# A change to a kernel

A Trainium2 kernel in raw Bass. Each change is traced through the code before it is run; then its result is given, and at the end why.

## The inputs

From the reference program:

~~~python
kernel_name = 'mk_gnn_ffn_d1_gnn_r32_958f5f'
~~~

The reference program's inputs, by name, type and shape:

~~~text
x: float32 [3125, 256]
src: int32 [50000]
dst: int32 [50000]
edge_attr_5: float32 [50000, 5]
node_type_19: int32 [3125]
L0_gnn_Wk: float32 [19, 256, 192]
L0_gnn_bk: float32 [19, 192]
L0_gnn_Wq: float32 [19, 256, 192]
L0_gnn_bq: float32 [19, 192]
L0_gnn_Wv: float32 [19, 256, 192]
L0_gnn_bv: float32 [19, 192]
L0_gnn_Wa: float32 [19, 512, 256]
L0_gnn_ba: float32 [19, 256]
L0_gnn_gamma: float32 [19, 256]
L0_gnn_beta: float32 [19, 256]
L0_gnn_w_time: float32 [32]
L0_gnn_b_time: float32 [32]
L0_ffn_gate_w: float32 [256, 16]
L0_ffn_gate_b: float32 [16]
L0_ffn_w1: float32 [16, 256, 512]
L0_ffn_b1: float32 [16, 512]
L0_ffn_w2: float32 [16, 512, 256]
L0_ffn_b2: float32 [16, 256]
L0_ffn_gamma: float32 [256]
L0_ffn_beta: float32 [256]
~~~

## The kernel

This version passes the check below. Parts that the changes do not touch are left out, as marked.

~~~python
from contextlib import ExitStack
import concourse.bass as bass
from concourse import mybir
P = 128
F32 = mybir.dt.float32
BF16 = mybir.dt.bfloat16
I32 = mybir.dt.int32
ALU = mybir.AluOpType
ACT = mybir.ActivationFunctionType
AX_X = mybir.AxisListType.X
RMAX = bass.bass_isa.ReduceOp.max
NODES = 3125
EDGES = 50000
TILES = -(-NODES // P)
TYPES = 19
IN = 256
KC = IN // P
PROJ = 192
TD = 32
HEADS = 4
DK = 56
HD = HEADS * DK
HEAD_SCALE = 1.0 / 56.0 ** 0.5
EPS = 1e-5
WCOLS = 2 * PROJ + DK
ROW = 2 * HD
EXPERTS = 16
FF = 512
FC = FF // P
EC = 400
HG = 20
C = 4
BLOCKS = 2 * TILES
WIN = 8
WCOL = WIN * C
GMAX = -(-(2 * EDGES // C + BLOCKS + 4 * WIN) // 16) * 16
UNITS = EC // 4
PAD_SLOT = 1.3e7
ROUND = 1.5 * 2.0 ** 23
TWO_PI = 6.283185307179586
PEN = -1e30
MINIT = -1e20
SUMW = HEADS * (DK + 1)
PVW = SUMW + TD
PAY = 5
PCOL = 2 * C
PW = 3 * TD
AHEAD = WIN // 2 + 2
RING = 4
TPG = 5
NG = TILES // TPG
HALF = TPG * P // 2
EW = KC * FF + FC * IN + FC
class Chain:
    def __init__(self, eng, sem):
        self.eng, self.sem, self.base, self.n = eng, sem, 0, 0
    def mark(self, ins):
        ins.then_inc(self.sem, 1)
        self.n += 1
    def wait(self, n=None):
        self.eng.wait_ge(self.sem, self.base + (self.n if n is None else n))
    def link(self, ins):
        self.mark(ins)
        self.wait()
    def at(self, base):
        self.base, self.n = base, 0
def build(nc, cst, ids, attr, x, types, Wk, Wv, Wq, bk, bv, bq, Wa, ba, gb, wt, bt,
          gate_w, gate_b, ew, b2, fgb, out):
    with ExitStack() as ctx:
        def sb(name, shape, dt=F32):
            return ctx.enter_context(nc.sbuf_tensor(name, shape, dt))
        def sem(name):
            return ctx.enter_context(nc.semaphore(name))
        ell = nc.dram_tensor("ell", [GMAX * C * P, PAY], F32, kind="Internal").ap()
        kv = nc.dram_tensor("kv", [TILES * P + 1, ROW], F32, kind="Internal").ap()
# ... lines 76 to 87 left out
        acc_all = sb("acc", [P, BLOCKS, PVW])
        acc = acc_all[:, :, 0:SUMW].rearrange("p b (h d) -> p b h d", h=HEADS)
# ... lines 90 to 96 left out
        ARENA = 26600
        arena = sb("arena", [P, ARENA])
        class Arena:
            def __init__(self, at=0):
                self.at = at
            def take(self, *shape, dt=F32):
                n = 1
                for s in shape:
                    n *= s
                words = n if dt != BF16 else (n + 1) // 2
                v = arena[:, self.at:self.at + words]
                self.at += words
                assert self.at <= ARENA, self.at
                if dt != F32:
                    v = v.bitcast(dt)
                if len(shape) == 2:
                    v = v.rearrange("p (a b) -> p a b", a=shape[0])
                elif len(shape) == 3:
                    v = v.rearrange("p (a b c) -> p a b c", a=shape[0], b=shape[1])
                elif len(shape) == 4:
                    v = v.rearrange("p (a b c d) -> p a b c d", a=shape[0], b=shape[1], c=shape[2])
                return v
        bank = [ctx.enter_context(nc.psum_tensor(f"bank{i}", [P, 512], F32)) for i in range(8)]
        s1 = Arena()
# ... lines 121 to 151 left out
        chunks = s1.take(TILES)
        startf = s1.take(BLOCKS + 1)
        fillf = s1.take(4)
        at_hist = s1.at
# ... lines 156 to 160 left out
        at_q = s2.at
        q_rest = s2.take(KC, TYPES, PROJ - DK)
        xm = arena[:, at_q:at_q + TYPES * IN].rearrange("p (t k n) -> p t k n", t=TYPES, k=KC)
        b_kvq = s2.take(WCOLS)
        bq_rest = s2.take(PROJ - DK)
        xt = s2.take(KC, P)
        xtile = s2.take(2, IN)
# ... lines 168 to 170 left out
        typrow_i = typrow.bitcast(I32)
        s3 = Arena()
        payw = s3.take(RING * WCOL, PAY)
        payw_i = payw.bitcast(I32)
        emb = s3.take(2 * WCOL, 3, TD)
        piece = s3.take(P)
        piecet = s3.take(P)
        rnd = s3.take(2, C * PW)
        embw = s3.take(PCOL, 3, TD)
        embb = s3.take(PCOL, 3, TD)
        penal = s3.take(2 * WCOL)
        roundc = s3.take(1)
        idx = [s3.take(C, dt=I32) for _ in range(4)]
        rows = s3.take(4 * C, ROW)
        qe = s3.take(C, DK)
        prod = s3.take(C, HEADS, DK)
        att = [s3.take(C + 1, HEADS) for _ in range(2)]
        ex = [s3.take(C + 1, HEADS) for _ in range(2)]
        pv = [s3.take(C + 1, PVW) for _ in range(2)]
        pvh = [v[:, :, 0:SUMW].rearrange("p c (h d) -> p c h d", h=HEADS) for v in pv]
        wtb = s3.take(2, TD)
        s4 = Arena()
        w_out = s4.take(KC, TYPES, IN)
        at_b = s4.at
        w_low = s4.take(TYPES, IN)
        xm4 = arena[:, at_b:at_b + TYPES * IN].rearrange("p (t k n) -> p t k n", t=TYPES, k=KC)
        b_out = s4.take(IN)
        gb_sb = s4.take(2 * IN)
        xt4 = s4.take(KC, P)
        xtile4 = s4.take(2, IN)
        oh_type4 = s4.take(P)
        part = s4.take(2, HD)
        inv = s4.take(BLOCKS, HEADS)
        typrow4 = s4.take(TILES * P)
        typrow4_i = typrow4.bitcast(I32)
        xraw = arena[:, 0:TILES * IN].rearrange("p (t n) -> p t n", t=TILES)
        ln4 = s4.take(2, IN)
        xn2 = accflat[:, 0:TILES * IN].rearrange("p (t n) -> p t n", t=TILES)
        s5 = Arena()
        xn2t = s5.take(KC, TILES * P)
# ... lines 211 to 227 left out
        names = """s_con s_ids s_attr s_x s_wt s_w s_typ s_out s_dve s_ln s_sq s_zero s_oh s_hps s_hcp s_deg s_mdeg
            s_start s_rows s_copy s_oht s_pg s_slot s_hold s_fill s_kvz s_log s_xtile s_tp s_xt s_mask s_kmm s_kout
            s_kvw s_ohty s_payw s_idx s_gap s_ang s_dvw s_emb s_ex s_pe s_pvd s_dv3 s_pa0 s_pa1 s_g0 s_g1 s_g2 s_g3 s_pvc s_ptp s_ptc s_pang s_rnd s_pen s_e0
            s_pool3 s_sc0 s_sc1 s_agg s_init s_dvf s_dvs s_xn
            s_last s_w40 s_w41 s_w4m s_gb s_typ4 s_x4 s_tp4 s_xt4 s_m4 s_mm4 s_y4 s_oht4
            s_bn s_xraw s_gbp s_z4 s_x5 s_tp5 s_t5 s_w5 s_gps s_lg s_xn2 s_e5 s_e5d s_gst s_gtp
            s_gt s_b2p s_hp s_relu s_op s_acc5 s_we0 s_we1 s_o5 s_dv4 s_mo""".split()
        S = {n: sem(n) for n in names}
        s_pa, s_sc = ([S[f"{n}{i}"] for i in range(2)] for n in ("s_pa", "s_sc"))
        s_g = [S[f"s_g{i}"] for i in range(4)]
        s_we, s_w4 = [S["s_we0"], S["s_we1"]], [S["s_w40"], S["s_w41"]]
        block = ctx.enter_context(nc.Block())
        GROUPS = EC // HG
        def chunk_range(eng, b):
            lo = eng.value_load(start_i[0:1, bass.ds(b, 1)], min_val=0, max_val=GMAX - 64)
            hi = eng.value_load(start_i[0:1, bass.ds(b + 1, 1)], min_val=1, max_val=GMAX - 48)
            return lo, hi
        def chunk_total(eng):
            return eng.value_load(start_i[0:1, BLOCKS:BLOCKS + 1], min_val=BLOCKS, max_val=GMAX - 48)
        def flat(ap):
            return ap.rearrange("p o n -> p (o n)")
        @block.sync
        def _(sp):
# ... lines 251 to 255 left out
            for k in range(2):
                sp.dma_start(kv[0:1, HD * k:HD * k + HD], zero[0:1, 0:HD]).then_inc(S["s_kvz"], 16)
            for l in range(2):
                sp.wait_ge(S["s_start"], l + 1)
                lo = sp.value_load(fills_i[0:1, 2 * l:2 * l + 1], min_val=0, max_val=GMAX // 16 - 1)
                hi = sp.value_load(fills_i[0:1, 2 * l + 1:2 * l + 2], min_val=1, max_val=GMAX // 16)
                with sp.Fori(lo, hi, 1) as i:
                    sp.dma_start(ell_fill[bass.ds(i, 1), :, :].rearrange("o p w -> (o p) w"),
# ... lines 264 to 267 left out
            for k in range(KC):
                sp.dma_start(w_kvq[:, k, :, 0:PROJ], Wk[:, k, :, :]).then_inc(S["s_w"], 16)
                sp.dma_start(w_kvq[:, k, :, PROJ:2 * PROJ], Wv[:, k, :, :]).then_inc(S["s_w"], 16)
                sp.dma_start(w_kvq[:, k, :, 2 * PROJ:WCOLS], Wq[:, k, :, 0:DK]).then_inc(S["s_w"], 16)
                sp.dma_start(q_rest[:, k, :, :], Wq[:, k, :, DK:PROJ]).then_inc(S["s_w"], 16)
            sp.dma_start(b_kvq[0:TYPES, 0:PROJ], bk).then_inc(S["s_w"], 16)
            sp.dma_start(b_kvq[0:TYPES, PROJ:2 * PROJ], bv).then_inc(S["s_w"], 16)
            sp.dma_start(b_kvq[0:TYPES, 2 * PROJ:WCOLS], bq[:, 0:DK]).then_inc(S["s_w"], 16)
            sp.dma_start(bq_rest[0:TYPES, :], bq[:, DK:PROJ]).then_inc(S["s_w"], 16)
            sp.dma_start(typrow_i, types.to_broadcast([P, TILES * P])).then_inc(S["s_typ"], 16)
            with sp.Fori(0, TILES, 1) as t:
                row = sp.snap(t * P + 1)
                sp.wait_ge(S["s_kout"], 3 * t + 3)
                sp.dma_start(kv[bass.ds(row, P), :], kvt).then_inc(S["s_kvw"], 16)
            sp.wait_ge(S["s_kvw"], 16 * TILES)
            total = chunk_total(sp)
            sp.dma_start(wtb[:, 0, :], wt.to_broadcast([P, TD])).then_inc(S["s_wt"], 16)
            sp.dma_start(wtb[:, 1, :], bt.to_broadcast([P, TD])).then_inc(S["s_wt"], 16)
            def window(w, at):
                sp.dma_start(payw[:, at, :].rearrange("p (i c) w -> p i (c w)", c=C),
                             ell_win[w, :, :, :].rearrange("o p i w -> (o p) i w")).then_inc(S["s_payw"], 16)
# ... lines 289 to 304 left out
            sp.wait_ge(S["s_pool3"], 1)
            sp.wait_ge(S["s_payw"], 16 * ((total + WIN - 1) // WIN + 2))
            for k in range(KC):
                sp.dma_start(w_out[:, k, :, :], Wa[:, k, :, :]).then_inc(s_w4[k], 16)
# ... lines 309 to 335 left out
        def _(pool):
            pool.memset(dummy[:, :], 0.0).then_inc(S["s_hold"], 1)
            def hold(n):
                pool.wait_ge(S["s_hold"], n)
                pool.tensor_tensor(dummy[:, 0:1], dummy[:, 1:2], dummy[:, 2:3], ALU.add).then_inc(S["s_hold"], 1)
            for l in range(2):
# ... lines 342 to 347 left out
                with pool.Fori(0, UNITS // 2, 1) as i:
                    for b in range(2):
                        pool.wait_ge(S["s_slot"], 2 * i + b + 1 + l * UNITS)
                        hold(2 * i + b + 2 + l * (UNITS + 1))
                        for c in range(4):
                            pool.indirect_dma_start(
                                out=ell, out_offset=bass.IndirectOffsetOnAxis(ap=slot[:, b, c:c + 1], axis=0),
                                in_=stage[:, b, c, :], in_offset=None, bounds_check=GMAX * C * P - 1,
                                oob_is_err=False).then_inc(s_sc[b], 16)
            total = chunk_total(pool)
            pool.wait_ge(S["s_kvw"], 16 * TILES)
            pool.wait_ge(S["s_kvz"], 32)
            HELD = 1 + 2 * (UNITS + 1)
            def gather(g, j):
                pool.wait_ge(S["s_payw"], 16 * (g // WIN + 1))
                pool.tensor_copy(idx[j], payw_i[:, bass.ds((g % (RING * WIN)) * C, C), 0:1]
                                 .rearrange("p c o -> p (c o)")).then_inc(S["s_idx"], 1)
                pool.wait_ge(S["s_idx"], g + 1)
                hold(g + HELD)
                for c in range(C):
                    pool.indirect_dma_start(
                        out=rows[:, j * C + c, :], out_offset=None, in_=kv,
                        in_offset=bass.IndirectOffsetOnAxis(ap=idx[j][:, c:c + 1], axis=0)).then_inc(s_g[j], 16)
            for j in range(4):
                if j == 3:
                    pool.wait_ge(S["s_pvd"], 1)
                gather(j, j)
            rounds = (total + 5) // 4
            with pool.Fori(1, rounds, 1) as h:
                for j in range(4):
# ... lines 378 to 385 left out
        def _(act):
# ... lines 387 to 401 left out
            def typed_in(t, first=False):
                act.wait_ge(S["s_tp"], t + 1)
                if not first:
                    act.wait_ge(S["s_mask"], TYPES * t)
                act.copy(xt, bank[2][:, 0:IN].rearrange("p (k n) -> p k n", k=KC)).then_inc(S["s_xt"], 1)
            def kv_out(t, first=False):
                act.wait_ge(S["s_kmm"], TYPES * (t + 1))
                if not first:
                    act.wait_ge(S["s_kvw"], 16 * t)
                act.copy(kvt[:, 0:PROJ], bank[3][:, 0:PROJ]).then_inc(S["s_kout"], 1)
                act.copy(kvt[:, HD:HD + PROJ], bank[3][:, PROJ:2 * PROJ]).then_inc(S["s_kout"], 1)
                act.copy(flat(qs[:, bass.ds(t, 1), :]), bank[3][:, 2 * PROJ:WCOLS]).then_inc(S["s_kout"], 1)
            typed_in(0, True)
            typed_in(1)
# ... lines 416 to 420 left out
            def piece_in(i):
                act.wait_ge(S["s_payw"], 16 * (i // (WIN // 2) + 1))
                if not (isinstance(i, int) and i == 0):
                    act.wait_ge(S["s_ptp"], i)
                act.copy(piece[:, 0:PCOL * PAY], payw[:, bass.ds((i % (RING * WIN // 2)) * PCOL, PCOL), :]
                         .rearrange("p c w -> p (c w)")).then_inc(S["s_pvc"], 1)
            def piece_turned(i):
                act.wait_ge(S["s_ptp"], i + 1)
                if not (isinstance(i, int) and i == 0):
                    act.wait_ge(S["s_pang"], i)
                act.copy(piecet[0:PCOL * PAY, :], bank[2][0:PCOL * PAY, 0:P]).then_inc(S["s_ptc"], 1)
            def rounded(i):
                act.wait_ge(S["s_pang"], i + 1)
                if not (isinstance(i, int) and i == 0):
                    act.wait_ge(S["s_ang"], i)
                act.activation(rnd[:, 0, :], bank[3][:, 0:C * PW], ACT.Identity, bias=roundc)
                act.activation(rnd[:, 1, :], bank[4][:, 0:C * PW], ACT.Identity, bias=roundc).then_inc(S["s_rnd"], 1)
            def cosines(w):
                act.wait_ge(S["s_ang"], (WIN // 2) * (w + 1))
                at = bass.ds((w % 2) * WCOL, WCOL)
                act.activation(emb[:, at, :, :], emb[:, at, :, :], ACT.Sin, scale=-TWO_PI).then_inc(S["s_emb"], 1)
            def embed_rows(g, j):
                act.wait_ge(s_g[j], 16 * C * (g // 4 + 1))
                act.wait_ge(S["s_emb"], g // WIN + 1)
                src = emb[:, bass.ds((g % (2 * WIN)) * C, C), 1, :]
                for k in range(2):
                    act.copy(rows[:, j * C:(j + 1) * C, HD * k + PROJ:HD * k + HD], src).then_inc(S["s_gap"], 1)
            def exponentials(g, b):
                act.wait_ge(S["s_ex"], g + 2)
                act.activation(pvh[b][:, :, :, DK], ex[b], ACT.Exp, scale=HEAD_SCALE).then_inc(S["s_pe"], 1)
                act.copy(pv[b][:, 0:C, SUMW:PVW], emb[:, bass.ds((g % (2 * WIN)) * C, C), 0, :]).then_inc(S["s_e0"], 1)
            def attend(g, j):
                exponentials(g, j % 2)
                embed_rows(g + 2, (j + 2) % 4)
                if j % 2 == 0:
                    piece_in(g // 2 + AHEAD + 2)
                else:
                    piece_turned(g // 2 + AHEAD + 2)
                    rounded(g // 2 + AHEAD + 1)
            act.wait_ge(S["s_init"], 1)
            for i in range(AHEAD + 2):
                piece_in(i)
                piece_turned(i)
                if i < AHEAD + 1:
                    rounded(i)
            cosines(0)
            embed_rows(0, 0)
            embed_rows(1, 1)
            total = chunk_total(act)
            with act.Fori(0, total, 1) as g:
                with act.If(g % 2 == 0):
                    with act.If(g % 4 == 0):
# ... lines 473 to 475 left out
                    with act.If(g % WIN == 2):
                        cosines((g + 2 * AHEAD) // WIN)
                with act.Else():
                    with act.If(g % 4 == 1):
# ... lines 480 to 482 left out
            def typed_in4(t, first=False):
                act.wait_ge(S["s_tp4"], t + 1)
                if not first:
                    act.wait_ge(S["s_m4"], TYPES * t)
                act.copy(xt4, bank[2][:, 0:IN].rearrange("p (k n) -> p k n", k=KC)).then_inc(S["s_xt4"], 1)
# ... lines 488 to 493 left out
            def turned5(t, b):
                act.wait_ge(S["s_tp5"], t + 1)
                src = bank[b][:, 0:IN].rearrange("p (k n) -> p k n", k=KC)
                act.copy(tt5[:, b, :, :], src)
                act.copy(xn2t[:, :, bass.ds(t * P, P)], src).then_inc(S["s_t5"], 1)
# ... lines 499 to 502 left out
            act.wait_ge(S["s_e5"], 1)
            act.activation(top[:, 3, :], top[:, 2, :], ACT.Exp).then_inc(S["s_e5d"], 1)
            with act.Fori(0, TILES, 1) as t:
                act.wait_ge(S["s_gtp"], t + 1)
                act.copy(gt_sb[0:EXPERTS, :], bank[2][0:EXPERTS, 0:P]).then_inc(S["s_gt"], 1)
            def relu(e, b, gi, first=False):
                it = (2 * e + b) * NG + gi
                hb = (b * NG + gi) % 2
                for f in range(FC):
                    for hh in range(2):
                        act.wait_ge(S["s_hp"], it * FC * 2 + f * 2 + hh + 1)
                        if f == 0 and hh == 0 and not first:
                            act.wait_ge(S["s_op"], (it - 1) * TPG)
                        act.activation(ht[:, hb, f, hh * HALF:(hh + 1) * HALF], bank[2 * (f % 2) + hh][:, 0:HALF],
                                       ACT.Relu, bias=wexp[:, b, EW - FC + f:EW - FC + f + 1]).then_inc(S["s_relu"], 1)
# ... lines 518 to 527 left out
        def _(pe):
            def counts(n, b, l, first=False):
                pe.wait_ge(S["s_oh"], n + 1 + l * GROUPS)
                if not first:
                    pe.wait_ge(S["s_hcp"], n - 1 + l * GROUPS)
                for c in range(HG):
                    last = pe.matmul(bank[b][:, c * TILES:(c + 1) * TILES], ohl[:, b, c, :],
                                     ohh[:, b, c, 0:TILES], start=True, stop=True)
                last.then_inc(S["s_hps"], 1)
# ... lines 537 to 564 left out
            def turn(t, b, first=False):
                pe.wait_ge(S["s_xtile"], t + 1)
                if not first:
                    pe.wait_ge(S["s_xt"], t)
                for k in range(KC):
                    last = pe.transpose(bank[2][:, k * P:(k + 1) * P], xtile[:, b, k * P:(k + 1) * P], ident)
                last.then_inc(S["s_tp"], 1)
            def typed(t, first=False):
                pe.wait_ge(S["s_ohty"], t + 1)
                if not first:
                    pe.wait_ge(S["s_kout"], 3 * t)
                pe.matmul(bank[3][:, 0:WCOLS], oh_type[0:TYPES, :], b_kvq[0:TYPES, :], start=True, stop=False)
                for y in range(TYPES):
                    pe.wait_ge(S["s_mask"], TYPES * t + y + 1)
                    for k in range(KC):
                        last = pe.matmul(bank[3][:, 0:WCOLS], xm[:, y, k, :], w_kvq[:, k, y, :], start=False,
                                         stop=(y == TYPES - 1 and k == KC - 1))
                    last.then_inc(S["s_kmm"], 1)
# ... lines 583 to 592 left out
            def piece_turn(i):
                pe.wait_ge(S["s_pvc"], i + 1)
                if not (isinstance(i, int) and i == 0):
                    pe.wait_ge(S["s_ptc"], i)
                pe.transpose(bank[2][:, 0:P], piece, ident).then_inc(S["s_ptp"], 1)
            def piece_angles(i):
                pe.wait_ge(S["s_ptc"], i + 1)
                if not (isinstance(i, int) and i == 0):
                    pe.wait_ge(S["s_ang"], i)
                for k in range(2):
                    last = pe.matmul(bank[3 + k][:, 0:C * PW], piecet[0:PCOL * PAY, :],
                                     embw[0:PCOL * PAY, k * C:(k + 1) * C, :, :].rearrange("p c k d -> p (c k d)"),
                                     start=True, stop=True)
                last.then_inc(S["s_pang"], 1)
            def chunk(g, b):
                pe.wait_ge(S["s_pvd"], g + 2)
                pe.wait_ge(S["s_e0"], g + 1)
                for c in range(C):
                    last = pe.matmul(bank[b][:, 0:PVW], ident, pv[b][:, c, :], start=(c == 0), stop=(c == C - 1))
                last.then_inc(s_pa[b], 1)
            total = chunk_total(pe)
            pe.wait_ge(S["s_init"], 1)
# ... lines 615 to 624 left out
            def turn4(t, b, first=False):
                pe.wait_ge(S["s_x4"], t + 1)
                if not first:
                    pe.wait_ge(S["s_xt4"], t)
                for k in range(KC):
                    last = pe.transpose(bank[2][:, k * P:(k + 1) * P], xtile4[:, b, k * P:(k + 1) * P], ident)
                last.then_inc(S["s_tp4"], 1)
            def typed4(t, first=False):
                pe.wait_ge(S["s_oht4"], t + 1)
                if not first:
                    pe.wait_ge(S["s_y4"], t)
                pe.matmul(bank[3][:, 0:IN], oh_type4[0:TYPES, :], b_out[0:TYPES, :], start=True, stop=False)
                for y in range(TYPES):
                    pe.wait_ge(S["s_m4"], TYPES * t + y + 1)
                    for k in range(KC):
                        last = pe.matmul(bank[3][:, 0:IN], xm4[:, y, k, :], w_out[:, k, y, :], start=False,
                                         stop=(y == TYPES - 1 and k == KC - 1))
                    last.then_inc(S["s_mm4"], 1)
# ... lines 643 to 657 left out
            def turn5(t, b):
                pe.wait_ge(S["s_x5"], t + 1)
                for k in range(KC):
                    last = pe.transpose(bank[b][:, k * P:(k + 1) * P], xt5[:, b, k * P:(k + 1) * P], ident)
                last.then_inc(S["s_tp5"], 1)
            def gates(t, b):
                pe.wait_ge(S["s_t5"], t + 1)
                for k in range(KC):
                    pe.matmul(bank[2 + b][:, 0:EXPERTS], tt5[:, b, k, :], gw_sb[:, k, :], start=(k == 0), stop=False)
                pe.matmul(bank[2 + b][:, 0:EXPERTS], ones_row[:, :], gb16[0:1, :], start=False, stop=True)\
                    .then_inc(S["s_gps"], 1)
# ... lines 669 to 711 left out
            def pair(e, first=False, final=False):
                for n, (b, gi) in enumerate(order):
                    if n + 1 < len(order):
                        hidden(e, *order[n + 1])
                    elif not final:
                        hidden(e + 1, 0, 0)
                    outs(e, b, gi, first and n == 0)
# ... lines 719 to 725 left out
        def _(dve):
# ... lines 727 to 740 left out
            for l in range(2):
                ch.mark(dve.tensor_scalar(pay_i[:, l, :, 0], ids_i[:, 1 - l, :], 1.0, None, ALU.add))
                ch.mark(dve.memset(pay[:, l, :, PAY - 1], 1.0))
            ch.wait()
            def one_hots(n, b, l, first=False):
                if not first:
                    dve.wait_ge(S["s_hps"], n - 1 + l * GROUPS)
                at = bass.ds(n * HG, HG)
                dve.tensor_tensor(ohl[:, b, :, :], iota.unsqueeze(1).to_broadcast([P, HG, P]),
                                  lof[:, l, at].unsqueeze(2).to_broadcast([P, HG, P]), ALU.is_equal)
                dve.tensor_tensor(ohh[:, b, :, 0:TILES], iota[:, 0:TILES].unsqueeze(1).to_broadcast([P, HG, TILES]),
                                  hif[:, l, at].unsqueeze(2).to_broadcast([P, HG, TILES]), ALU.is_equal)\
                    .then_inc(S["s_oh"], 1)
            def row_parts(u, b, l):
                dve.tensor_copy(lohs[:, b, :, :], lohb[:, l, bass.ds(u * 4, 4), :]).then_inc(S["s_rows"], 1)
# ... lines 756 to 843 left out
            def ln_rest(k):
                me, mo, ve, vo = (stats[:, :, j] for j in (1, 4, 2, 5))
                ch.mark(dve.tensor_tensor(lnv[:, 0, :], me, mo, ALU.add))
                ch.mark(dve.tensor_tensor(lnv[:, 1, :], me, mo, ALU.subtract))
                ch.link(dve.tensor_tensor(lnv[:, 2, :], ve, vo, ALU.add))
                ch.mark(dve.tensor_scalar(lnv[:, 0, :], lnv[:, 0, :], 0.5, None, ALU.mult))
                ch.mark(dve.tensor_tensor(lnv[:, 1, :], lnv[:, 1, :], lnv[:, 1, :], ALU.mult))
                ch.link(dve.tensor_scalar(lnv[:, 2, :], lnv[:, 2, :], 1.0 / IN, EPS, ALU.mult, ALU.add))
                dve.scalar_tensor_tensor(lnv[:, 3, :], lnv[:, 1, :], 0.25, lnv[:, 2, :], ALU.mult, ALU.add)\
                    .then_inc(S["s_ln"], 1)
                dve.wait_ge(S["s_sq"], k)
                ch.link(dve.reciprocal(lnv[:, 5, :], lnv[:, 4, :]))
            dve.wait_ge(S["s_x"], 16)
            with dve.Fori(0, TILES, 1) as t:
                dve.bn_stats(flat(stats[:, bass.ds(t, 1), :]), flat(xn[:, bass.ds(t, 1), :])).then_inc(S["s_dvs"], 1)
            dve.wait_ge(S["s_dvs"], TILES)
            ln_rest(1)
# ... lines 861 to 864 left out
            for j in range(3):
                n = min(DK, PROJ - DK - j * DK)
                ch.mark(dve.tensor_tensor(q[:, :, :, 0:n], q[:, :, :, 0:n], q_rest[:, :, :, j * DK:j * DK + n], ALU.add))
                ch.link(dve.tensor_tensor(qb[:, 0:n], qb[:, 0:n], bq_rest[0:TYPES, j * DK:j * DK + n], ALU.add))
            ch.mark(dve.tensor_copy(typrow, typrow_i))
            ch.link(dve.memset(kvt, 0.0))
            def tile_in(t, b, first=False):
                if not first:
                    dve.wait_ge(S["s_tp"], t - 1)
                tl = flat(xn[:, bass.ds(t, 1), :])
                dve.tensor_scalar(xtile[:, b, :], tl, mean[:, bass.ds(t, 1)], rstd[:, bass.ds(t, 1)],
                                  ALU.subtract, ALU.mult).then_inc(S["s_xtile"], 1)
                dve.wait_ge(S["s_xtile"], t + 1)
                dve.tensor_scalar(tl, xtile[:, b, :], 0.0, None, ALU.add).then_inc(S["s_xn"], 1)
            def masks(t, first=False):
                if not first:
                    dve.wait_ge(S["s_kmm"], TYPES * (t - 1) + 1)
                dve.tensor_scalar(oh_type[0:TYPES, :], typrow[0:TYPES, bass.ds(t * P, P)], pidx[0:TYPES, :], None,
                                  ALU.is_equal).then_inc(S["s_ohty"], 1)
                dve.wait_ge(S["s_xt"], t + 1)
                kinds = typrow[:, bass.ds(t * P, P)].unsqueeze(1).to_broadcast([P, KC, P])
                for y in range(TYPES):
                    if not first:
                        dve.wait_ge(S["s_kmm"], TYPES * (t - 1) + y + 1)
                    dve.scalar_tensor_tensor(xm[:, y, :, :], kinds, float(y), xt, ALU.is_equal, ALU.mult)\
                        .then_inc(S["s_mask"], 1)
# ... lines 891 to 894 left out
            with dve.Fori(0, (TILES - 3) // 2, 1) as i:
                for b in range(2):
                    masks(2 * i + b + 1)
                    tile_in(2 * i + b + 3, (b + 1) % 2)
            masks(TILES - 2)
            masks(TILES - 1)
            dve.wait_ge(S["s_kvw"], 16 * TILES)
            dve.wait_ge(S["s_xn"], TILES)
            dve.wait_ge(S["s_wt"], 32)
            ch.mark(dve.memset(acc[:, :, :, :], 0.0))
            ch.mark(dve.memset(esum[:, :, :], 0.0))
            ch.mark(dve.memset(rows[:, 3 * C:4 * C, :], 0.0))
            ch.mark(dve.memset(roundc, ROUND))
            ch.mark(dve.memset(piece, 0.0))
            for b in range(2):
                ch.mark(dve.memset(pv[b], 0.0))
            ch.mark(dve.tensor_scalar(wtb[:, 1, :], wtb[:, 1, :], TWO_PI / 4, None, ALU.add))
            ch.wait()
            for b in range(2):
                ch.mark(dve.memset(pvh[b][:, C, :, DK], 1.0))
            ch.link(dve.tensor_scalar(wtb, wtb, 1.0 / TWO_PI, None, ALU.mult))
            for k, emb_part in enumerate((embw, embb)):
                sel = (embsel[:, 0:3 * PCOL].rearrange("p (c k) -> p c k", c=PCOL) if k == 0
                       else embsel[:, 3 * PCOL:4 * PCOL].unsqueeze(2).to_broadcast([P, PCOL, 3]))
                ch.mark(dve.tensor_tensor(emb_part, sel.unsqueeze(3).to_broadcast([P, PCOL, 3, TD]),
                                          wtb[:, k, :].unsqueeze(1).unsqueeze(1).to_broadcast([P, PCOL, 3, TD]),
                                          ALU.mult))
            ch.wait()
            ch.link(dve.tensor_tensor(embw, embw, embb, ALU.add))
            for b in range(2):
                dve.memset(bank[b][:, :], 0.0).then_inc(s_pa[b], 1)
                dve.wait_ge(s_pa[b], 1)
            dve.memset(ex[0], 0.0).then_inc(S["s_ex"], 1)
            dve.wait_ge(S["s_ex"], 1)
            dve.memset(init_done[:, :], 0.0).then_inc(S["s_init"], 1)
            def angles(i):
                at = bass.ds((i % WIN) * PCOL, PCOL)
                dve.wait_ge(S["s_rnd"], i + 1)
                if not (isinstance(i, int) and i == 0):
                    dve.wait_ge(S["s_pen"], i)
                dve.tensor_scalar(penal[:, at], payw_i[:, bass.ds((i % (RING * WIN // 2)) * PCOL, PCOL), 0], 0.0, PEN,
                                  ALU.is_equal, ALU.mult).then_inc(S["s_pen"], 1)
                for k in range(2):
                    ins = dve.scalar_tensor_tensor(
                        emb[:, bass.ds((i % WIN) * PCOL + k * C, C), :, :].rearrange("p c k d -> p (c k d)"),
                        rnd[:, k, :], ROUND, bank[3 + k][:, 0:C * PW], ALU.subtract, ALU.subtract)
                ins.then_inc(S["s_ang"], 1)
            def fold(prev, b):
                c3.link(scale(prev, b))
                c3.mark(add(prev, b))
            def scale(prev, b):
                tot = acc_all[:, bass.ds(prev, 1), 0:SUMW].rearrange("p o (h d) -> p (o h) d", h=HEADS)
                return dve.tensor_tensor(tot, tot, pvh[b][:, C, :, DK].unsqueeze(2).to_broadcast([P, HEADS, DK + 1]),
                                         ALU.mult)
            def add(prev, b):
                tot = flat(acc_all[:, bass.ds(prev, 1), :])
                return dve.tensor_tensor(tot, tot, bank[b][:, 0:PVW], ALU.add)
            def chunk(g, b, own, prev2):
                at = bass.ds(dve.snap((g % (2 * WIN)) * C, min_val=0, max_val=2 * WCOL - C), C)
                dve.wait_ge(S["s_emb"], g // WIN + 1)
                c3.mark(dve.tensor_tensor(qe[:, :, DK - TD:DK], emb[:, at, 2, :],
                                          own[:, DK - TD:DK].unsqueeze(1).to_broadcast([P, C, TD]), ALU.add))
                c3.wait(1)
                dve.wait_ge(S["s_gap"], 2 * g + 2)
                keys = rows[:, bass.ds((g % 4) * C, C), 0:HD].rearrange("p c (h d) -> p c h d", h=HEADS)
                c3.mark(dve.tensor_tensor(prod, keys, qe.unsqueeze(2).to_broadcast([P, C, HEADS, DK]), ALU.mult))
                c3.wait(2)
                dve.wait_ge(S["s_ex"], g + 1)
                c3.mark(dve.tensor_reduce(att[b][:, 0:C, :], prod, AX_X, ALU.add))
                values_before(g, 1 - b)
                dve.wait_ge(s_pa[b], g // 2 + 1)
                c3.mark(scale(prev2, b))
                c3.wait(3)
                c3.mark(dve.tensor_tensor(att[b][:, 0:C, :], att[b][:, 0:C, :],
                                          penal[:, at].unsqueeze(2).to_broadcast([P, C, HEADS]), ALU.add))
                c3.wait(4)
                c3.mark(add(prev2, b))
                if b == 0:
                    angles(g // 2 + AHEAD)
                c3.wait(5)
                c3.link(dve.tensor_reduce(att[1 - b][:, C, :], att[b].rearrange("p c h -> p h c"), AX_X, ALU.max))
                dve.tensor_tensor(ex[b], att[b], att[1 - b][:, C, :].unsqueeze(1).to_broadcast([P, C + 1, HEADS]),
                                  ALU.subtract).then_inc(S["s_ex"], 1)
            def values_before(g, b):
                dve.wait_ge(S["s_pe"], g + 1)
                vals = rows[:, bass.ds(((g + 3) % 4) * C, C), HD:ROW].rearrange("p c (h d) -> p c h d", h=HEADS)
                dve.tensor_tensor(pvh[b][:, 0:C, :, 0:DK], vals, pvh[b][:, 0:C, :, DK].unsqueeze(3)
                                  .to_broadcast([P, C, HEADS, DK]), ALU.mult).then_inc(S["s_pvd"], 1)
            c3 = Chain(dve, S["s_dv3"])
            PER = 7
            for i in range(AHEAD):
                angles(i)
            dve.memset(ex[1], 0.0).then_inc(S["s_pe"], 1)
            total = chunk_total(dve)
            before, before2 = (dve.alloc_register(n) for n in ("block_before", "block_before2"))
            dve.reg_mov(before, 0)
            dve.reg_mov(before2, 0)
            with dve.Fori(0, 2, 1) as l:
                with dve.Fori(0, TILES, 1) as tile:
                    blk = l * TILES + tile
                    lo, hi = chunk_range(dve, blk)
                    own = flat(qs[:, bass.ds(tile, 1), :])
                    dve.wait_ge(S["s_ex"], lo + 1)
                    c3.at(lo * PER + blk * 3)
                    for b in range(2):
                        c3.mark(dve.memset(att[b][:, C, :], MINIT))
                    c3.mark(dve.tensor_scalar(qe[:, :, 0:DK - TD], own[:, 0:DK - TD].unsqueeze(1)
                                              .to_broadcast([P, C, DK - TD]), 0.0, None, ALU.add))
                    with dve.Fori(lo, hi, 1) as g:
                        prev2 = dve.snap(before2, min_val=0, max_val=BLOCKS - 1)
                        marks = dve.snap(g * PER + (blk + 1) * 3, min_val=3, max_val=GMAX * PER)
                        for b in range(2):
                            with (dve.Else() if b else dve.If(g % 2 == 0)):
                                c3.at(marks)
                                chunk(g, b, own, prev2)
                                assert c3.n == PER, c3.n
                        dve.reg_mov(before2, before)
                        dve.reg_mov(before, blk)
            prev2 = dve.snap(before2, min_val=0, max_val=BLOCKS - 1)
            for b in range(2):
                with (dve.Else() if b else dve.If(total % 2 == 0)):
                    c3.at(total * PER + BLOCKS * 3)
                    dve.wait_ge(s_pa[b], total // 2 + 1)
                    if b == 0:
                        angles(total // 2 + AHEAD)
                    fold(prev2, b)
                    values_before(total, 1 - b)
                    dve.wait_ge(s_pa[1 - b], (total + 1) // 2 + 1)
                    c3.wait()
                    fold(BLOCKS - 1, 1 - b)
            dve.memset(ex[1], 0.0).then_inc(S["s_pvd"], 4)
            dve.wait_ge(S["s_gap"], 2 * total + 4)
            dve.wait_ge(S["s_emb"], (total + 5) // WIN + 1)
            dve.wait_ge(S["s_ptp"], (total + 1) // 2 + AHEAD + 2)
            dve.wait_ge(S["s_pang"], total // 2 + AHEAD + 2)
            dve.wait_ge(S["s_rnd"], total // 2 + AHEAD + 1)
            dve.wait_ge(S["s_ang"], total // 2 + AHEAD + 1)
            dve.wait_ge(S["s_dv3"], total * PER + BLOCKS * 3 + 4)
            dve.wait_ge(S["s_pool3"], 1)
            ch.mark(dve.tensor_scalar(inv, acc[:, :, :, DK], 1e-16, None, ALU.add))
            dve.memset(init_done[:, :], 0.0).then_inc(S["s_last"], 1)
            ch.wait()
            ch.link(dve.reciprocal(inv, inv))
            for k in range(KC):
                dve.wait_ge(s_w4[k], 32)
                dve.tensor_tensor(w_out[:, k, :, :], w_out[:, k, :, :], w_low, ALU.add).then_inc(S["s_w4m"], 1)
            dve.wait_ge(S["s_typ4"], 16)
            dve.wait_ge(S["s_w4m"], KC)
            ch.link(dve.tensor_copy(typrow4, typrow4_i))
            def tile_in4(t, b, first=False):
                if not first:
                    dve.wait_ge(S["s_tp4"], t - 1)
                for l in range(2):
                    blk = bass.ds(t + l * TILES, 1)
                    c4.mark(dve.tensor_tensor(part[:, l, :].rearrange("p (h d) -> p h d", h=HEADS),
                                              acc[:, blk, :, 0:DK].rearrange("p o h d -> p (o h) d"),
                                              flat(inv[:, blk, :]).unsqueeze(2).to_broadcast([P, HEADS, DK]), ALU.mult))
                c4.wait()
                c4.link(dve.tensor_tensor(xtile4[:, b, 0:HD], part[:, 0, :], part[:, 1, :], ALU.add))
                dve.tensor_tensor(xtile4[:, b, HD:IN], flat(esum[:, bass.ds(t, 1), :]),
                                  flat(esum[:, bass.ds(t + TILES, 1), :]), ALU.add).then_inc(S["s_x4"], 1)
            def one_hot4(t):
                dve.tensor_scalar(oh_type4[0:TYPES, :], typrow4[0:TYPES, bass.ds(t * P, P)], pidx[0:TYPES, :], None,
                                  ALU.is_equal).then_inc(S["s_oht4"], 1)
            def masks4(t, first=False):
                if not first:
                    dve.wait_ge(S["s_mm4"], TYPES * (t - 1) + 1)
                one_hot4(t)
                dve.wait_ge(S["s_xt4"], t + 1)
                kinds = typrow4[:, bass.ds(t * P, P)].unsqueeze(1).to_broadcast([P, KC, P])
                for y in range(TYPES):
                    if not first:
                        dve.wait_ge(S["s_mm4"], TYPES * (t - 1) + y + 1)
                    dve.scalar_tensor_tensor(xm4[:, y, :, :], kinds, float(y), xt4, ALU.is_equal, ALU.mult)\
                        .then_inc(S["s_m4"], 1)
            def residual4(t):
                dve.wait_ge(S["s_mm4"], TYPES * (t + 1))
                tl = flat(xn[:, bass.ds(t, 1), :])
                dve.tensor_tensor(tl, bank[3][:, 0:IN], tl, ALU.add).then_inc(S["s_y4"], 1)
                dve.wait_ge(S["s_y4"], t + 1)
                dve.bn_stats(flat(stats[:, bass.ds(t, 1), :]), tl).then_inc(S["s_bn"], 1)
            c4 = Chain(dve, S["s_dv4"])
            PER4 = 3
            def step4(t, b, first=False):
                masks4(t, first)
                if not first:
                    residual4(t - 1)
                c4.at((t + 2) * PER4)
                tile_in4(t + 2, b)
# ... lines 1084 to 1099 left out
            def scale4(t, first=False):
                if not first:
                    dve.wait_ge(S["s_gbp"], t)
                one_hot4(t)
                c4.at(k4 + t * 4)
                tl, ti = flat(xn[:, bass.ds(t, 1), :]), bass.ds(t, 1)
                c4.link(dve.tensor_scalar(ln4[:, 0, :], tl, mean[:, ti], rstd[:, ti], ALU.subtract, ALU.mult))
                dve.wait_ge(S["s_gbp"], t + 1)
                c4.link(dve.tensor_tensor(ln4[:, 1, :], ln4[:, 0, :], bank[4][:, 0:IN], ALU.mult))
                c4.link(dve.tensor_tensor(ln4[:, 0, :], ln4[:, 1, :], bank[4][:, IN:2 * IN], ALU.add))
                c4.link(dve.tensor_tensor(tl, ln4[:, 0, :], xraw[:, ti, :].rearrange("p o n -> p (o n)"), ALU.add))
                dve.bn_stats(flat(stats[:, ti, :]), tl).then_inc(S["s_z4"], 1)
            scale4(0, True)
            with dve.Fori(1, TILES, 1) as t:
# ... lines 1114 to 1117 left out
            def tile_in5(t, b, first=False):
                if not first:
                    dve.wait_ge(S["s_tp5"], t - 1)
                ti = bass.ds(t, 1)
                dve.tensor_scalar(xt5[:, b, :], flat(xn[:, ti, :]), mean[:, ti], rstd[:, ti], ALU.subtract, ALU.mult)\
                    .then_inc(S["s_x5"], 1)
                dve.tensor_scalar(flat(xn2[:, ti, :]), flat(xn[:, ti, :]), mean[:, ti], rstd[:, ti],
                                  ALU.subtract, ALU.mult).then_inc(S["s_xn2"], 1)
            def logits(t, b):
                dve.wait_ge(S["s_gps"], t + 1)
                dve.tensor_scalar(flat(logit[:, bass.ds(t, 1), :]), bank[2 + b][:, 0:EXPERTS], 0.0, None, ALU.add)\
                    .then_inc(S["s_lg"], 1)
# ... lines 1130 to 1159 left out
            def bias5(t, first=False):
                if not first:
                    dve.wait_ge(S["s_mo"], t)
                dve.tensor_scalar(gstat, flat(gate[:, bass.ds(t, 1), :]), 0.0, None, ALU.add).then_inc(S["s_gst"], 1)
                dve.wait_ge(S["s_b2p"], t + 1)
                dve.tensor_scalar(flat(moe[:, bass.ds(t, 1), :]), bank[3][:, 0:IN], 0.0, None, ALU.add)\
                    .then_inc(S["s_mo"], 1)
# ... lines 1167 to 1181 left out
            with dve.Fori(0, TILES, 1) as t:
                dve.bn_stats(flat(stats[:, bass.ds(t, 1), :]), flat(moe[:, bass.ds(t, 1), :])).then_inc(S["s_bn"], 1)
            dve.wait_ge(S["s_bn"], 2 * TILES)
            ln_rest(4)
# ... lines 1186 to 1192 left out
def kernel(x, src, dst, edge_attr_5, node_type_19, L0_gnn_Wk, L0_gnn_bk, L0_gnn_Wq, L0_gnn_bq, L0_gnn_Wv, L0_gnn_bv,
# ... lines 1194 to 1199 left out
    def rows_first(a, *shape):
        return a
# ... lines 1202 to 1227 left out
    for name, v in ins.items():
        v = np.ascontiguousarray(v)
        arrays[f"in_{name}_dram"] = v
        args[name] = nc.dram_tensor(f"in_{name}_dram", v.shape, mb.dt.from_np(v.dtype), kind="ExternalInput").ap()
    args["out"] = nc.dram_tensor("out_dram", (TILES * P, IN), mb.dt.float32, kind="ExternalOutput").ap()
# ... lines 1233 to 1236 left out
~~~

## The check

Each version is built for the chip and then run in the instruction-level simulator with its race detector on. The run must end, and the outputs must be finite and agree with the reference within bounds. A version can fail by a data race, a semaphore race, a deadlock, NaN or inf, wrong values, a read of memory that it has not written, or a refusal by the build. The simulator fills memory that was never written with NaN and refuses most reads of bytes that still belong to an earlier tile.

## Change 1, to the kernel above

~~~diff
--- before.py
+++ after.py
@@ -186,9 +186,10 @@
         prod = s3.take(C, HEADS, DK)
         att = [s3.take(C + 1, HEADS) for _ in range(2)]
         ex = [s3.take(C + 1, HEADS) for _ in range(2)]
-        pv = [s3.take(C + 1, PVW) for _ in range(2)]
+        pv = [s3.take(C, PVW) for _ in range(2)]
         pvh = [v[:, :, 0:SUMW].rearrange("p c (h d) -> p c h d", h=HEADS) for v in pv]
         wtb = s3.take(2, TD)
+        rescale = s3.take(4, HEADS)
         s4 = Arena()
         w_out = s4.take(KC, TYPES, IN)
         at_b = s4.at
@@ -447,7 +448,10 @@
                     act.copy(rows[:, j * C:(j + 1) * C, HD * k + PROJ:HD * k + HD], src).then_inc(S["s_gap"], 1)
             def exponentials(g, b):
                 act.wait_ge(S["s_ex"], g + 2)
-                act.activation(pvh[b][:, :, :, DK], ex[b], ACT.Exp, scale=HEAD_SCALE).then_inc(S["s_pe"], 1)
+                act.wait_ge(s_pa[b], g // 2 + 1)
+                act.activation(pvh[b][:, 0:C, :, DK], ex[b][:, 0:C, :], ACT.Exp, scale=HEAD_SCALE)
+                act.activation(rescale[:, bass.ds(g % 4, 1), :], ex[b][:, C:C + 1, :], ACT.Exp,
+                               scale=HEAD_SCALE).then_inc(S["s_pe"], 1)
                 act.copy(pv[b][:, 0:C, SUMW:PVW], emb[:, bass.ds((g % (2 * WIN)) * C, C), 0, :]).then_inc(S["s_e0"], 1)
             def attend(g, j):
                 exponentials(g, j % 2)
@@ -910,8 +914,7 @@
                 ch.mark(dve.memset(pv[b], 0.0))
             ch.mark(dve.tensor_scalar(wtb[:, 1, :], wtb[:, 1, :], TWO_PI / 4, None, ALU.add))
             ch.wait()
-            for b in range(2):
-                ch.mark(dve.memset(pvh[b][:, C, :, DK], 1.0))
+            ch.mark(dve.memset(rescale, 1.0))
             ch.link(dve.tensor_scalar(wtb, wtb, 1.0 / TWO_PI, None, ALU.mult))
             for k, emb_part in enumerate((embw, embb)):
                 sel = (embsel[:, 0:3 * PCOL].rearrange("p (c k) -> p c k", c=PCOL) if k == 0
@@ -939,42 +942,42 @@
                         emb[:, bass.ds((i % WIN) * PCOL + k * C, C), :, :].rearrange("p c k d -> p (c k d)"),
                         rnd[:, k, :], ROUND, bank[3 + k][:, 0:C * PW], ALU.subtract, ALU.subtract)
                 ins.then_inc(S["s_ang"], 1)
-            def fold(prev, b):
-                c3.link(scale(prev, b))
+            def fold(prev, b, at4):
+                c3.link(scale(prev, at4))
                 c3.mark(add(prev, b))
-            def scale(prev, b):
+            def scale(prev, at4):
                 tot = acc_all[:, bass.ds(prev, 1), 0:SUMW].rearrange("p o (h d) -> p (o h) d", h=HEADS)
-                return dve.tensor_tensor(tot, tot, pvh[b][:, C, :, DK].unsqueeze(2).to_broadcast([P, HEADS, DK + 1]),
+                return dve.tensor_tensor(tot, tot, flat(rescale[:, bass.ds(at4, 1), :]).unsqueeze(2).to_broadcast([P, HEADS, DK + 1]),
                                          ALU.mult)
             def add(prev, b):
                 tot = flat(acc_all[:, bass.ds(prev, 1), :])
                 return dve.tensor_tensor(tot, tot, bank[b][:, 0:PVW], ALU.add)
             def chunk(g, b, own, prev2):
                 at = bass.ds(dve.snap((g % (2 * WIN)) * C, min_val=0, max_val=2 * WCOL - C), C)
+                at_rows = bass.ds(dve.snap((g % 4) * C, min_val=0, max_val=3 * C), C)
                 dve.wait_ge(S["s_emb"], g // WIN + 1)
                 c3.mark(dve.tensor_tensor(qe[:, :, DK - TD:DK], emb[:, at, 2, :],
                                           own[:, DK - TD:DK].unsqueeze(1).to_broadcast([P, C, TD]), ALU.add))
                 c3.wait(1)
                 dve.wait_ge(S["s_gap"], 2 * g + 2)
-                keys = rows[:, bass.ds((g % 4) * C, C), 0:HD].rearrange("p c (h d) -> p c h d", h=HEADS)
+                keys = rows[:, at_rows, 0:HD].rearrange("p c (h d) -> p c h d", h=HEADS)
                 c3.mark(dve.tensor_tensor(prod, keys, qe.unsqueeze(2).to_broadcast([P, C, HEADS, DK]), ALU.mult))
                 c3.wait(2)
                 dve.wait_ge(S["s_ex"], g + 1)
                 c3.mark(dve.tensor_reduce(att[b][:, 0:C, :], prod, AX_X, ALU.add))
-                values_before(g, 1 - b)
-                dve.wait_ge(s_pa[b], g // 2 + 1)
-                c3.mark(scale(prev2, b))
-                c3.wait(3)
-                c3.mark(dve.tensor_tensor(att[b][:, 0:C, :], att[b][:, 0:C, :],
-                                          penal[:, at].unsqueeze(2).to_broadcast([P, C, HEADS]), ALU.add))
-                c3.wait(4)
-                c3.mark(add(prev2, b))
                 if b == 0:
                     angles(g // 2 + AHEAD)
-                c3.wait(5)
+                c3.wait(3)
+                c3.link(dve.tensor_tensor(att[b][:, 0:C, :], att[b][:, 0:C, :],
+                                          penal[:, at].unsqueeze(2).to_broadcast([P, C, HEADS]), ALU.add))
                 c3.link(dve.tensor_reduce(att[1 - b][:, C, :], att[b].rearrange("p c h -> p h c"), AX_X, ALU.max))
                 dve.tensor_tensor(ex[b], att[b], att[1 - b][:, C, :].unsqueeze(1).to_broadcast([P, C + 1, HEADS]),
                                   ALU.subtract).then_inc(S["s_ex"], 1)
+                dve.wait_ge(s_pa[b], g // 2 + 1)
+                c3.mark(scale(prev2, (g + 2) % 4))
+                values_before(g, 1 - b)
+                c3.wait(6)
+                c3.mark(add(prev2, b))
             def values_before(g, b):
                 dve.wait_ge(S["s_pe"], g + 1)
                 vals = rows[:, bass.ds(((g + 3) % 4) * C, C), HD:ROW].rearrange("p c (h d) -> p c h d", h=HEADS)
@@ -1017,11 +1020,12 @@
                     dve.wait_ge(s_pa[b], total // 2 + 1)
                     if b == 0:
                         angles(total // 2 + AHEAD)
-                    fold(prev2, b)
+                    fold(prev2, b, (total + 2) % 4)
+                    c3.wait()
                     values_before(total, 1 - b)
                     dve.wait_ge(s_pa[1 - b], (total + 1) // 2 + 1)
                     c3.wait()
-                    fold(BLOCKS - 1, 1 - b)
+                    fold(BLOCKS - 1, 1 - b, (total + 3) % 4)
             dve.memset(ex[1], 0.0).then_inc(S["s_pvd"], 4)
             dve.wait_ge(S["s_gap"], 2 * total + 4)
             dve.wait_ge(S["s_emb"], (total + 5) // WIN + 1)
~~~

### Trace

1. The diff, hunk by hunk.
 - `pv` shrinks from C+1 to C rows. `rescale` (4 slots of HEADS) is taken after `wtb`, which moves down.
 - `exponentials` gains a wait on `s_pa[b]`. Its one Exp becomes two, into `pvh[b][:, 0:C, :, DK]` and `rescale[g % 4]`; `s_pe` sits on the second.
 - The two memsets of `pvh[b][:, C, :, DK]` become one memset of `rescale` to 1.0.
 - `fold` and `scale` take a slot index. In `chunk`, `angles` and the `ex` write move ahead of the `s_pa` wait, `scale`, `values_before` and `add`.
 - The epilogue passes slots `(total + 2) % 4` and `(total + 3) % 4` and gains a `c3.wait()` after the first fold.

2. Shapes and space. PVW = 260. In s3 words, `pv` starts at 17793 and now ends at 19873; `wtb` ends at 19937 and `rescale` at 19953, against 20457 before. `ex[b][:, C:C+1, :]` is [P,1,4], as is the `rescale` slot. `flat` gives [P,4], broadcast to [P,4,57], which matches `tot`. All operands are fp32 in SBUF with at most one PSUM input. `wtb` is loaded after `sp.wait_ge(S["s_kvw"], 16 * TILES)`, when the typed projection has drained, so its new place is free of that stage.

3. Is `rescale` written before it is read? Chunk 0 reads slot 2 and chunk 1 reads slot 3, both set by the memset, which `ch.link` on `wtb` waits for. Chunk 2 reads slot 0, written by `exponentials(0)`. `s_pe` is 1 after the `ex[1]` memset and g+2 after `exponentials(g)`. `values_before(1, ...)` in chunk 1 waited for `s_pe` >= 2, so slot 0 is complete. For chunk 11, slot 1 comes from `exponentials(9)`, and `values_before(10, ...)` waited for 11 = 9+2. Closed.

4. Is a slot overwritten too early? `exponentials(4)` writes slot 0, last read by `scale` in chunk 2. It waits for `s_ex` >= 6, posted by chunk 4, and chunk 2 executed `c3.wait(6)`, which covers its `scale`. That ordering holds.

5. Does ACT now overwrite `pv[b]` under the PE? `exponentials(2)` waits for `s_pa[0]` >= 2: one from the bank memset, one from PE chunk 0. The removed implication (`s_ex` after the DVE's `s_pa` wait) is therefore replaced on ACT. PE chunk 0 waited for `s_pvd` >= 2, which also covers the DVE's reads of that `pv`. The two Exps share one increment on ScalarE, a strict FIFO; `rounded` publishes a pair likewise. No overlap is found here.

6. Can the earlier `angles` deadlock? In chunk g (even) it needs `rounded(g/2 + 6)`, issued in ACT `attend(g-1)`. That needs `s_ex` >= g+1, already posted, and `s_pa` of PE chunk g-3, whose `s_pvd` need is g-1, posted in chunk g-2. The PE loop (lines 615 to 624) is hidden. The final counts `(total + 1) // 2 + AHEAD + 2` for `s_ptp` and `total // 2 + AHEAD + 2` for `s_pang` put turns on even steps and angle matmuls on odd ones. The angle matmul needed is then from step g-3 and the turn from step g-2; even behind PE chunk g-2 it needs only `values_before(g-1)`. No cycle shows.

7. Does `angles` overwrite live `emb` or `penal`? At g = 8 it writes pair slot 10 % 8 = 2, last used by chunks 4 and 5. The wait for `s_rnd` >= 11 follows `exponentials(7)` on ACT, and the DVE reads of chunk 5 were waited for through the c3 chain. Closed.

8. Marks in the new chunk: qe 1, prod 2, reduce 3, penalty 4, max 5, scale 6, add 7. PER = 7 holds. The add now comes last, with no wait inside the chunk after it; the removed `c3.wait(5)` used to cover it.

9. Who waits for mark 7? Between chunks, `c3.wait(1)` at the next base needs every earlier mark plus one. A following chunk's `scale` is issued after that wait, so accumulation across ordinary chunks is ordered. At a block change, base grows by the three block marks and `c3.wait(1)` again covers the add. PE chunk g, which overwrites `bank[b]`, waits for `s_pvd` >= g+2, posted in DVE chunk g+1 after that wait. Bank reuse is safe.

10. What follows the last chunk's add? Take total = 400. Chunk 399 ends with `c3.wait(6)` and `c3.mark(add(prev2, b))`, updating the block of chunk 397. The epilogue runs `c3.at(total * PER + BLOCKS * 3)`, base 2800 + 150 = 2950, without waiting for it. Next is `dve.wait_ge(s_pa[b], total // 2 + 1)`, i.e. `s_pa[0]` >= 201, meaning PE chunk 398. That needed `s_pvd` >= 400, posted by `values_before(399, ...)`, which is issued before the add. This wait therefore proves nothing about the add.

11. Does `angles` close it for even total? It waits for `s_rnd` and for `s_pen` >= i, both posted without the last add: `s_pen` value i comes from the preceding `angles`, and `s_rnd` from ACT's `attend(399)`. No wait on `s_dv3` occurs. For odd total the branch has no `angles` at all.

12. `fold(prev2, b, ...)` then issues `scale`, which reads and writes `acc_all[prev2]`, the block of chunk total-2. If the last block has at least three chunks, chunks total-3 and total-2 share block 49, so `scale` reads exactly what the unwaited add writes. With 50000 edges over 3125 nodes, average degree is 16; with C = 4 the largest degree in the last tile gives several chunks, so the blocks coincide. `c3.link` waits only after `scale` is issued.

13. Does same-queue order suffice? The Trainium skill's VectorE page says the DRAIN is not a visibility fence and a same-engine read-after-write needs a semaphore. The kernel's Chain waits follow that rule everywhere else. The old chunk passed `c3.wait(5)` after its add, so this pair was ordered before. Now nothing orders it: a data race on `acc`.

14. Remaining epilogue: the new `c3.wait()` covers the first fold's add, and the second fold uses slot total-1, covered by the `s_pe` wait in `values_before(total, ...)`. The four marks match `BLOCKS * 3 + 4`.

15. Weighing. Ring, `pv` reuse, counts and cycles close. The unwaited final add followed by `scale` on the same accumulator exists for either parity of total and on every schedule. The forecast is that the race detector reports a data race on `acc`, before any value comparison.

Verdict before the run: it fails with a data race (chance of passing: 10 in 100).

### Result

The version failed with a data race.

~~~text
RaceCondition: Single-core race (core 0)
READ(acc) without proper synchronization with prior op WRITE(acc) which is DVE instruction #8314, but this READ is only synchronized with DVE instructions through #8313.
Prior Instruction I-6984 : DVE TensorTensor wait:S[s_dv3]>=R[DVE_tmp_6981] out=[dt.float32@acc_set:R[DVE_tmp_6951][[13000, 128], [1, 260]]] in=[dt.float32@acc_set:R[DVE_tmp_6951][[13000, 128], [1, 260]], dt.float32@bank1_set:[[512, 128], [1, 260]]] op=AluOpType.add  update:S[s_dv3]++1
Current Instruction I-7052 : DVE TensorTensor out=[dt.float32@acc_set:R[DVE_tmp_7057][[13000, 128], [1, 228]]] in=[dt.float32@acc_set:R[DVE_tmp_7057][[13000, 128], [1, 228]], dt.float32@arena_set:R[DVE_tmp_7069][[26600, 128], [1, 4], [0, 57]]] op=AluOpType.mult  update:S[s_dv3]++1
~~~

## Trying a fix

Steps 10 to 13 found this. Instruction #8314, the add from `bank1`, is mark 7 of the last, odd chunk. The READ of `acc` is the epilogue's first `scale`, ordered only through #8313. A wait at the epilogue's base, before either parity's first fold, must cover that add.

~~~diff
--- before.py
+++ after.py
@@ -1018,4 +1018,5 @@
                 with (dve.Else() if b else dve.If(total % 2 == 0)):
                     c3.at(total * PER + BLOCKS * 3)
+                    c3.wait()
                     dve.wait_ge(s_pa[b], total // 2 + 1)
                     if b == 0:
~~~

The base counts seven marks per chunk and three per block, so `c3.wait()` with no new marks waits for exactly the last add, for either parity. All those marks are already issued, so no deadlock arises and the final count of 4 stays. Slots, the second fold and `s_pe` waits recount cleanly. The left risk is a later hidden fault, since `rescale` lies where `typrow4` is loaded, likely after `s_last`. Chance of passing: 90 in 100.

The patched version passed the check.

The run confirms that `c3.wait()` at the epilogue's base cures the race for the even total; the odd branch did not run, and the patched version was not run on a chip. The wait also holds back the `s_pa` wait and the last `angles`, which do not need the last add. Directly before the first `fold` it would cover the same add. That `typrow4` is loaded after `s_last` was a guess at a left-out line, marked as likely.

## Why change 1 failed

The deciding rule, that a same-engine read-after-write needs a semaphore, is in the Trainium skill's VectorE page. In the passing kernel the add was mark 6, and the `c3.link` on the max reduce then waited for 7 marks, which included it.

Harm on a chip is unclear for this run. That page measured that one intervening DVE op removes the staleness, and an even total puts the three `angles` instructions in between. An odd total has none (not run).

The trace in hindsight. Steps 10 to 13 decided it, by the real cause.

Step 8 is false where it says "the removed `c3.wait(5)` used to cover it". The old marks were qe 1, prod 2, reduce 3, scale 4, penalty 5, add 6, max 7, so the cover was the wait for 7 in `c3.link`. Step 13 repeats the error: the old chunk did pass `c3.wait(5)` after its add, but that wait counts only five marks, so it is not what ordered the pair.

The runs settle the missing wait for even total; odd total is not run. Step 6 rested partly on the hidden PE loop; the patched version kept the early `angles` and ran to the end, so no deadlock came of them for this input. Step 12 inferred the shared block from average degree, and the reported conflict on `acc` supports it.

To carry over. When a loop body is reordered so that an accumulator update becomes its last marked instruction, check which wait covers the final trip's update before the epilogue touches the same accumulator. A wait at the head of the next trip does not exist there.
